# A change to a kernel

A Trainium2 kernel in raw Bass. Each change is traced through the code before it is run; then its result is given, and at the end why.

## The kernel

This version passes the check below. Parts that the changes do not touch are left out, as marked.

~~~python
import math
from contextlib import ExitStack
from dataclasses import dataclass
from typing import Callable
import concourse.bass as bass
from concourse import mybir
F32 = mybir.dt.float32
F16 = mybir.dt.float16
BF16 = mybir.dt.bfloat16
I32 = mybir.dt.int32
U32 = mybir.dt.uint32
ACT = mybir.ActivationFunctionType
# ... lines 13 to 15 left out
P = 128
B, T, D = 16, 100, 256
S = 361
H, DH = 16, 16
KC = D // P
# ... lines 21 to 29 left out
def need(eng, sem, value):
    if not isinstance(value, int) or value > 0:
        eng.wait_ge(sem, value)
# ... lines 33 to 89 left out
class Pool:
    def __init__(self, nc, stage, at, spent=()):
        self.nc, self.stage, self.at = nc, stage, at
        self.spent, self.allocated, self.owned = list(spent), [], []
    def sb(self, name, shape, dt=F32):
        tile = self.nc.alloc_sbuf_tensor_at(f"{self.stage}_{name}", shape, dt, offset=self.at)
        self.at += -(-math.prod(shape[1:]) * BYTES[dt] // 32) * 32
        return tile
    def fresh(self, name):
        self.owned.append(self.nc.alloc_semaphore(f"{self.stage}_{name}"))
        return self.owned[-1]
    def sem(self, name):
        self.allocated.append(self.spent.pop(0) if self.spent else self.fresh(name))
        return self.allocated[-1]
# ... lines 104 to 120 left out
class Constants:
    def __init__(self, nc, m, g_xattn, g_ffn):
        self.ident = m.sb("ident", [P, P])
# ... lines 124 to 128 left out
    def build(self, pool):
        pool.memset(self.ident[:, :], 0.0).then_inc(self.zeroed, 1)
        pool.wait_ge(self.zeroed, 1)
        pool.affine_select(out=self.ident[:, :], in_=self.ident[:, :], compare_op=ALU.not_equal, fill=1.0,
# ... lines 133 to 141 left out
def attend0(nc, m, consts, psum, xs, prep, early, x_in, ctxT, Wq, bq, Wk, bk, Wv, bv, Wo, bo):
    ident, mhalf, tanhg = consts.ident, consts.mhalf, consts.tanhs[:, 0:1]
    GB, NG = 4, B // 4
# ... lines 145 to 197 left out
    def sync(sp):
# ... lines 199 to 205 left out
        def load_x(bs, loaded):
            at = slice(bs[0], bs[-1] + 1)
            sp.dma_start(xs[:, at, :], x_in[at].rearrange("b t d -> t b d")).then_inc(loaded, 16)
# ... lines 209 to 228 left out
    def gpsimd(pool):
# ... lines 230 to 253 left out
        def bias_x(b):
            pool.wait_ge(xhat_ready, b + 1)
            pool.wait_ge(scaled, 1)
            pool.tensor_tensor(xs[:, b, :], xs[:, b, :], bob[0:T, :], ALU.add).then_inc(x_biased, 1)
# ... lines 258 to 280 left out
    def vector(dve):
        measured = [0]
        def moments(bs):
            for b in bs:
                last = dve.bn_stats(stats[:, b, :], xs[:, b, :])
# ... lines 286 to 306 left out
        def normed(b):
            dve.wait_ge(newton_step, 4 * (GROUP_OF[b] + 1))
            need(dve, ready["xT"], b - 1)
            dve.tensor_scalar(xhat[b % 2][:, :], xs[:, b, :], mv[:, b, 0:1], rstd[:, b:b + 1],
# ... lines 311 to 339 left out
        def residual(t):
            dve.wait_ge(ready["out"], t + 1)
            dve.wait_ge(x_biased, t + 1)
            dve.scalar_tensor_tensor(out=xs[:, t, :], in0=ring_bank("out", t)[0:T, 0:D], scalar=tanhg[0:T, 0:1],
                                     in1=xs[:, t, :], op0=ALU.mult, op1=ALU.add).then_inc(x_ready, 1)
        dve.memset(vn[:, :, :, :], 0.0).then_inc(vn_zeroed, 1)
        dve.wait_ge(consts.built, 2)
        strips = ident[:, :].rearrange("p (r x) -> p r x", x=2 * DH)
        dve.tensor_reduce(own[:, 0:1], strips[:, :, 0:DH], XY, ALU.add)
        dve.tensor_reduce(own[:, 1:2], strips[:, :, DH:2 * DH], XY, ALU.add).then_inc(masks_set, 1)
        dve.tensor_copy(identb[:, :], ident[:, :]).then_inc(masks_set, 1)
# ... lines 351 to 369 left out
        dve.tensor_scalar(bob[:, :], bob[:, :], tanhg[:, 0:1], None, ALU.mult).then_inc(scaled, 1)
# ... lines 371 to 408 left out
    def scalar(act):
        def take_xT(b):
            act.wait_ge(ready["xT"], b + 1)
            need(act, ready["query"], b - 1)
            act.activation(xT[b % 2][:, :, :], ring_bank("xT", b)[:, 0:KC * T].rearrange("p (c t) -> p c t", c=KC), ACT.Copy).then_inc(taken["xT"], 1)
# ... lines 414 to 418 left out
        def take_q(b):
# ... lines 420 to 422 left out
            for i in range(KC):
                for a in range(2):
                    last = act.activation(qz[b % 2][:, i, a, :], ring_bank("query", b)[:, i * T:(i + 1) * T], ACT.Identity,
                                          bias=bqm[:, i, a:a + 1], scale=own[:, a:a + 1])
# ... lines 427 to 438 left out
        def take_o(t):
            act.wait_ge(ready["sum"], t + 1)
            need(act, ready["out"], t)
            act.activation(oT[:, :], ring_bank("sum", t)[:, 0:KC * T], ACT.Copy).then_inc(taken["sum"], 1)
# ... lines 443 to 475 left out
    def tensor(pe):
# ... lines 477 to 482 left out
        def transposes(b):
            bank = into("xT", b)
            pe.wait_ge(xhat_ready, b + 1)
            for c in range(KC):
                last = pe.transpose(bank[:, c * T:(c + 1) * T], xhat[b % 2][:, c * P:(c + 1) * P], ident[0:T, 0:T])
# ... lines 488 to 611 left out
        for name, at in ring[-2:]:
# ... lines 613 to 615 left out
class Early:
# ... lines 617 to 663 left out
    def scalar(self, act):
        act.wait_ge(self.rest_loaded, 16 * 7)
        act.activation(self.gexp[:, :], self.gexp[:, :], ACT.Exp, scale=-1.0).then_inc(self.gexp_ready, 1)
# ... lines 667 to 671 left out
    def vector(self, dve):
        own, rowsum, ident = self.own, self.rowsum, self.consts.ident
        strips = ident[:, :].rearrange("p (r x) -> p r x", x=32)
# ... lines 675 to 678 left out
        dve.tensor_reduce(self.lane[:, :], ident[:, :].rearrange("p (r m h) -> p h r m", m=8, h=4)[:, :, :, 0:2], XY, ALU.add).then_inc(self.masks_set, 1)
# ... lines 680 to 704 left out
def attend1(nc, m, consts, psum, xs, prep, early, fed, first, second):
    ident, mhalf, tanhg = consts.ident, consts.mhalf, consts.tanhs[:, 1:2]
    GB, NG = 4, B // 4
# ... lines 708 to 769 left out
    def gpsimd(pool):
# ... lines 771 to 774 left out
        def bias_x(b):
            pool.wait_ge(xhat_ready, b + 1)
            pool.wait_ge(bo_scaled, 1)
            pool.tensor_tensor(xs[:, b, :], xs[:, b, :], bob[0:T, :], ALU.add).then_inc(x_biased, 1)
# ... lines 779 to 805 left out
    def vector(dve):
        def moments(g):
            if g < 2:
                fed.summed(dve, g)
            for b in range(g * GB, (g + 1) * GB):
                last = dve.bn_stats(stats[:, b, :], xs[:, b, :])
# ... lines 812 to 830 left out
        def normed(b):
            dve.wait_ge(newton_step, 4 * (b // GB + 1))
            need(dve, ready["xT"], b - 1)
            dve.tensor_scalar(xhat[b % 2][:, :], xs[:, b, :], mv[:, b, 0:1], rstd[:, b:b + 1],
# ... lines 835 to 882 left out
        def residual(b):
            dve.wait_ge(ready["out"], b + 1)
            dve.wait_ge(x_biased, b + 1)
            dve.scalar_tensor_tensor(out=xs[:, b, :], in0=ring_bank("out", b)[0:T, 0:D], scalar=tanhg[0:T, 0:1],
                                     in1=xs[:, b, :], op0=ALU.mult, op1=ALU.add).then_inc(x_ready, 1)
# ... lines 888 to 946 left out
    def scalar(act):
# ... lines 948 to 952 left out
        def take_xT(b):
            act.wait_ge(ready["xT"], b + 1)
            need(act, ready["value_own"], b - NX + 1)
            act.activation(xT[b % NX][:, :, :], ring_bank("xT", b)[:, 0:KC * T].rearrange("p (c t) -> p c t", c=KC),
                           ACT.Copy).then_inc(taken["xT"], 1)
        def take_own(b):
# ... lines 959 to 962 left out
            for i in range(KC):
                for a in range(2):
                    act.activation(qz[b % NK][:, i, a, :], bank[:, i * T:(i + 1) * T], ACT.Identity, bias=bqm[:, i, a:a + 1], scale=own[:, a:a + 1])
# ... lines 966 to 980 left out
        def take_sum(b, i):
# ... lines 982 to 984 left out
            act.activation(osb[i][b % 2][:, :], ring_bank(name, b)[:, 0:HG * T], ACT.Copy).then_inc(taken[name], 1)
        def take_mixT(b):
            act.wait_ge(ready["mixT"], b + 1)
            need(act, ready["out"], b)
            act.activation(mixT[:, :, :], ring_bank("mixT", b)[:, 0:KC * T].rearrange("p (c t) -> p c t", c=KC), ACT.Copy).then_inc(taken["mixT"], 1)
# ... lines 990 to 1031 left out
    def tensor(pe):
# ... lines 1033 to 1044 left out
        def turn_max(b):
            bank = into("max", b)
            pe.wait_ge(max_done, (b + 1) * UNITS * HALVES)
            pe.transpose(bank[:, 0:T], negmax[b % 2][:, :], ident[0:T, 0:T]).then_inc(ready["max"], 1)
# ... lines 1049 to 1056 left out
        def turn_x(b):
            bank = into("xT", b)
            pe.wait_ge(xhat_ready, b + 1)
            for c in range(KC):
                last = pe.transpose(bank[:, c * T:(c + 1) * T], xhat[b % 2][:, c * P:(c + 1) * P], ident[0:T, 0:T])
# ... lines 1062 to 1125 left out
        def turn_sums(b, i):
# ... lines 1127 to 1129 left out
            for g_ in range(HG):
                last = pe.transpose(bank[0:T, g_ * P:(g_ + 1) * P], osb[i][b % 2][:, g_ * T:(g_ + 1) * T], ident[:, :])
# ... lines 1132 to 1151 left out
        def turn_mix(b):
            bank = into("mixT", b)
            pe.wait_ge(mix_ready, b + 1)
            for c in range(KC):
                last = pe.transpose(bank[:, c * T:(c + 1) * T], mix[:, c * P:(c + 1) * P], ident[0:T, 0:T])
# ... lines 1157 to 1225 left out
        for name, at in ring[-2:]:
# ... lines 1227 to 1231 left out
        self.eng, self.sem, self.n = eng, sem, 0
# ... lines 1233 to 1253 left out
    turn: Callable
    take_turn: Callable
    logits: Callable
    take_logits: Callable
    scale_bias: Callable
    scale_normed: Callable
    add_normed: Callable
    turn_taken: object
    logits_taken: object
    early_tensor: Callable = None
    early_scalar: Callable = None
def experts(nc, m, consts, psum, xs, name, x_out, router, router_b, pack1, pack2, b2, top, ff, shared):
    ident, mhalf, tanhg = consts.ident, consts.mhalf, consts.tanhs[:, 3:4] if shared else consts.tanhs[:, 2:3]
    N, GATHERS, SCATTERS = 3, 6, 4
    E = router.shape[1]
    TOK = B * T
    TILES = (TOK * top + E * (P - 1)) // P
    ALL = -(-TOK // P)
    NT = TILES
    FC = ff // P
    UNIT = 4
    U = FC // UNIT
    B1 = KC * ff
    GB, NG = 4, B // 4
    CB = top * B
    PAD_ROW = TOK * top
    BIG = -3.0e38
    xhat = m.sb("xhat", [T, B, D])
    xhd = nc.dram_tensor(f"{name}_normed", (TOK, D), F32).ap()
    ways = nc.dram_tensor(f"{name}_results", (PAD_ROW + TILES * P, D), F32).ap()
    stats, mv = m.sb("stats", [T, B, 6]), m.sb("mv", [T, B, 2])
    var, r0, newt, rstd = (m.sb(n, [T, B]) for n in ("var", "r0", "newt", "rstd"))
    rw, rb = m.sb("router", [P, KC, E]), m.sb("router_b", [P, E])
    tri, ones = m.sb("tri", [T, T]), m.sb("ones", [T, P])
    cols = m.sb("cols", [P, P])
    steps_of_p = m.sb("steps_of_p", [P, ALL])
    rev = m.sb("rev", [P, E])
    before = m.sb("before", [P, E, E])
    tok = m.sb("tok", [T, B])
    pad_row = m.sb("pad_row", [P, TILES])
    sel, key = m.sb("sel", [T, B, E]), m.sb("key", [T, B, E])
    w_loaded, consts_set, half_set, b2_loaded = (m.sem(n) for n in ("w_loaded", "consts_set", "half_set", "b2_loaded"))
    stats_ready, root_ready, newton_step = m.sem("stats_ready"), m.sem("root_ready"), m.sem("newton_step")
    xhat_ready, xhat_saved = m.sem("xhat_ready"), m.sem("xhat_saved")
    if shared:
        sw1_in, sb1_in, sw2_in, sb2_in = shared
        FS = sw1_in.shape[1] // P
        GT = GB * T
        sw = m.sb("sw", [P, KC * FS * P + FS * D])
        sw1 = sw[:, 0:KC * FS * P].rearrange("p (c f) -> p c f", c=KC)
# ... lines 1304 to 1309 stand in the diff
    else:
        xTr = [m.sb(f"xTr{i}", [P, KC, 2 * T]) for i in range(2)]
        b2all = m.sb("b2", [P, E, D])[:, :, :]
    turned, turn_taken, logits_ready, logits_taken = (m.sem(n) for n in ("turned", "turn_taken", "logits_ready", "logits_taken"))
    norm_steps = [0]
    def turned_in(i):
        return sxT[:, :, i * 2 * T:(i + 1) * 2 * T] if shared else xTr[i % 2][:, :, :]
    def norm_then(dve, instruction):
        instruction.then_inc(newton_step, 1)
        norm_steps[0] += 1
        dve.wait_ge(newton_step, norm_steps[0])
    def load(sp):
        sp.dma_start(rw[:, :, :], router.rearrange("(c p) e -> p c e", p=P)).then_inc(w_loaded, 16)
        if router_b is not None:
            sp.dma_start(rb[:, :], router_b.partition_broadcast(P)).then_inc(w_loaded, 16)
        if shared:
            sp.dma_start(sw1[:, :, :], sw1_in.rearrange("(c p) f -> p c f", p=P)).then_inc(sw_loaded, 16)
            with nc.allow_non_contiguous_dma("one bias a partition"):
                sp.dma_start(sb1[:, :], sb1_in.rearrange("(c p) -> p c", p=P)).then_inc(sw_loaded, 16)
            sp.dma_start(sw2[:, :, :], sw2_in.rearrange("(c p) d -> p c d", p=P)).then_inc(sw_loaded, 16)
            sp.dma_start(sb2[:, :], sb2_in.partition_broadcast(P)).then_inc(sw_loaded, 16)
        else:
            sp.dma_start(b2all, b2.partition_broadcast(P)).then_inc(b2_loaded, 16)
    def fill(pool):
        iota = pool.iota
        imprecise = dict(allow_small_or_imprecise_dtypes=True)
        pool.memset(ones[:, :], 1.0).then_inc(half_set, 1)
        pool.memset(before[:, :, :], 1.0).then_inc(half_set, 1)
        iota(cols[:, :], pattern=[[1, P]], base=0, channel_multiplier=0, **imprecise).then_inc(consts_set, 1)
        iota(steps_of_p[:, :], pattern=[[P, ALL]], base=0, channel_multiplier=0, **imprecise).then_inc(consts_set, 1)
        iota(rev[:, :], pattern=[[-1, E]], base=E, channel_multiplier=0, **imprecise).then_inc(consts_set, 1)
        iota(tok[:, :], pattern=[[T, B]], base=0, channel_multiplier=1, **imprecise).then_inc(consts_set, 1)
        iota(pad_row[:, :], pattern=[[P, TILES]], base=PAD_ROW + TOK, channel_multiplier=1, **imprecise).then_inc(consts_set, 1)
        pool.wait_ge(half_set, 2)
        pool.affine_select(out=tri[:, :], in_=ones[:, 0:T], compare_op=ALU.is_gt, fill=0.0, base=0,
                           pattern=[[1, T]], channel_multiplier=-1).then_inc(consts_set, 1)
        pool.affine_select(out=before[:, :, :], in_=before[:, :, :], compare_op=ALU.is_gt, fill=0.0, base=0,
                           pattern=[[1, E], [-1, E]], channel_multiplier=0).then_inc(consts_set, 1)
    def moments(dve, p):
        at = of_pair(p)
        for b in (2 * p, 2 * p + 1):
            last = dve.bn_stats(stats[:, b, :], xs[:, b, :])
        norm_then(dve, last)
        for b in (2 * p, 2 * p + 1):
            last = dve.bn_aggr(mv[:, b, :], stats[:, b, :])
        norm_then(dve, last)
        dve.tensor_scalar(var[:, at], mv[:, at, 1], EPS, None, ALU.add).then_inc(stats_ready, 1)
    def root(pool, p):
        at = of_pair(p)
        pool.wait_ge(stats_ready, p + 1)
        pool.tensor_tensor(r0[:, at], var[:, at], mhalf[0:T, :].to_broadcast([T, 2]), ALU.pow).then_inc(root_ready, 1)
    def normed(dve, p):
        at = of_pair(p)
# ... lines 1363 to 1365 left out
        norm_then(dve, dve.tensor_tensor(newt[:, at], newt[:, at], var[:, at], ALU.mult))
        norm_then(dve, dve.tensor_scalar(newt[:, at], newt[:, at], -0.5, 1.5, ALU.mult, ALU.add))
        norm_then(dve, dve.tensor_tensor(rstd[:, at], r0[:, at], newt[:, at], ALU.mult))
        for b in (2 * p, 2 * p + 1):
            dve.tensor_scalar(xhat[:, b, :], xs[:, b, :], mv[:, b, 0:1], rstd[:, b:b + 1],
                              ALU.subtract, ALU.mult).then_inc(xhat_ready, 1)
    def keep(sp, p):
        sp.wait_ge(xhat_ready, 2 * p + 2)
        sp.dma_start(xhd[2 * p * T:(2 * p + 2) * T].rearrange("(b t) d -> t b d", t=T), xhat[:, of_pair(p), :]).then_inc(xhat_saved, 16)
    def turn(pe, p, j, banks):
        pe.wait_ge(xhat_ready, 2 * p + 2)
        for c in range(KC):
            last = pe.transpose(banks[:, c, SPARE:SPARE + T], xhat[:, 2 * p + j, c * P:(c + 1) * P], ident[0:T, 0:T])
        last.then_inc(turned, 1)
    def take_turn(act, p, j, banks):
        act.wait_ge(turned, 2 * p + j + 1)
        if not shared:
            need(act, logits_ready, p - 1)
        act.activation(turned_in(p)[:, :, j * T:(j + 1) * T], banks[:, 0:KC, SPARE:SPARE + T], ACT.Copy).then_inc(turn_taken, 1)
    def logits(pe, p, bank):
        pe.wait_ge(w_loaded, 16 if router_b is None else 32)
        pe.wait_ge(turn_taken, 2 * p + 2)
        for j in range(2):
            for c in range(KC):
                last = pe.matmul(bank[0:T, SPARE + j * E:SPARE + (j + 1) * E], turned_in(p)[:, c, j * T:(j + 1) * T], rw[:, c, :],
                                 start=(c == 0), stop=(c == KC - 1))
        last.then_inc(logits_ready, 1)
    def take_logits(act, p, bank):
        act.wait_ge(logits_ready, p + 1)
        raw = sel if router_b is None else key
        act.activation(raw[:, of_pair(p), :], bank[0:T, SPARE:SPARE + 2 * E].rearrange("p (b e) -> p b e", e=E), ACT.Copy).then_inc(logits_taken, 1)
    def scale_bias(act):
        act.wait_ge(sw_loaded, 64)
        act.activation(sb2[:, :], sb2[:, :], ACT.Copy, scale=tanhg[:, 0:1]).then_inc(sb2_ready, 1)
    def scale_normed(act, p):
        act.wait_ge(xhat_ready, 2 * p + 2)
        need(act, base_step, 2 * (p - 1))
        act.activation(scaled_normed[p % 2][:, :, :], xhat[:, of_pair(p), :], ACT.Copy, scale=tanhg[0:T, 0:1]).then_inc(sx_ready, 1)
    def add_normed(pool, p):
        pool.wait_ge(sx_ready, p + 1)
        pool.tensor_tensor(xs[:, of_pair(p), :], xs[:, of_pair(p), :], scaled_normed[p % 2][:, :, :], ALU.add).then_inc(base_step, 1)
        pool.wait_ge(base_step, 2 * p + 1)
        pool.wait_ge(sb2_ready, 1)
        pool.tensor_tensor(xs[:, of_pair(p), :], xs[:, of_pair(p), :], sb2[0:T, :].unsqueeze(1).to_broadcast([T, 2, D]), ALU.add).then_inc(base_step, 1)
    prep = Prepared(load, fill, root, moments, normed, keep, turn, take_turn, logits, take_logits, scale_bias, scale_normed, add_normed,
                    turn_taken, logits_taken)
    def main(m, early=None):
        gates = m.sb("gates", [T, top, B])
        if shared:
# ... lines 1415 to 1420 stand in the diff
            parts = [m.sb(f"ways{i}", [T, GB, D])[:, :, :] for i in range(NG)]
            parts += [xhat[:, g * GB:(g + 1) * GB, :] for g in range(NG)]
        mask = m.sb("mask", [T, B, E])
        rowmax = m.sb("rowmax", [T, B])
        value = m.sb("value", [T, top, B])
        pick = m.sb("pick", [T, top, B, E])
        norm_sum, norm_rec = m.sb("norm_sum", [T, B]), m.sb("norm_rec", [T, B])
        picked = m.sb("picked", [T, top, B, E])
        rank, first = m.sb("rank", [T, CB]), m.sb("first", [T, CB])
        above = m.sb("above", [T, CB, ALL])
        tile_of, lane_of = m.sb("tile_of", [T, CB]), m.sb("lane_of", [T, CB])
        full = m.sb("full", [T, E, ALL])
        tiles_of, start, end = (m.sb(n, [T, E]) for n in ("tiles_of", "start", "end"))
        below = m.sb("below", [T, E, E])
        ranks = m.sb("ranks", [T, B, E])
        running = [m.sb(f"running{i}", [T, B, E]) for i in range(2)]
        in_tile = m.sb("in_tile", [T, CB, TILES], F16)
        tile_vals = m.sb("tile_vals", [T, CB, 2, TILES], F16)
        lane_at = m.at
        in_lane = m.sb("in_lane", [T, CB, P], F16)
        passed = m.sb("passed", [1, TILES, E])
        expert_f = m.sb("expert_f", [1, TILES])
        expert_of = m.sb("expert_of", [1, NT], I32)
        row_f, empty = m.sb("row_f", [P, TILES]), m.sb("empty", [P, TILES])
        from_row, to_row = m.sb("from_row", [P, NT], U32), m.sb("to_row", [P, NT], U32)
        def slots(what, shape, dt=F32):
            return [m.sb(f"{what}{i}", shape, dt) for i in range(N)]
        xT, hT = slots("xT", [P, KC, P]), slots("hT", [P, FC, P])
        xt = [m.sb(f"xt{i}", [P, D]) for i in range(GATHERS)]
        yt = [m.sb(f"yt{i}", [P, D]) for i in range(SCATTERS)]
        w1, w2 = slots("w1_", [P, B1 + FC]), slots("w2_", [P, FC * D])
        if shared:
            spare = Pool(nc, "ex1", lane_at)
            parts = [spare.sb(f"ways{i}", [T, GB, D])[:, :, :] for i in range(2)]
            parts += [xhat[:, g * GB:(g + 1) * GB, :] for g in range(NG)]
            parts += [w[0:T, 0:GB * D].rearrange("p (b d) -> p b d", d=D) for w in w1 + w2]
        PARTS_N = len(parts)
        ps_h, ps_y, ps_t = psum[:, 0:N, :], psum[:, N:2 * N, :], psum[:, 2 * N:2 * N + 2, :]
        route_step, exp_in, exp_out = m.sem("route_step"), m.sem("exp_in"), m.sem("exp_out")
        mask_ready, ranks_ready, onehots_ready, table_ready = (m.sem(n) for n in ("mask_ready", "ranks_ready", "onehots_ready", "table_ready"))
        expert_ready, rows_ready = m.sem("expert_ready"), m.sem("rows_ready")
        w1_in, w2_in = [m.sem(f"w1_in{i}") for i in range(N)], [m.sem(f"w2_in{i}") for i in range(N)]
        gathered = [m.fresh(f"gathered{i}") for i in range(GATHERS)]
        scattered = [m.fresh(f"scattered{i}") for i in range(SCATTERS)]
        xT_ready, xT_taken, h_ready, h_taken = (m.sem(n) for n in ("xT_ready", "xT_taken", "h_ready", "h_taken"))
        y_ready, y_taken = m.sem("y_ready"), m.sem("y_taken")
# ... lines 1467 to 1473 stand in the diff
        def shared_gelu(act, g, fs):
# ... lines 1475 to 1481 stand in the diff
            pe.wait_ge(turn_taken, (g + 1) * GB)
            for f in fs:
                need(pe, sh_taken, g * FS + f - 1)
                for c in range(KC):
                    last = pe.matmul(ps_h[:, f % 2, 0:GT], sw1[:, c, f * P:(f + 1) * P], sxT[:, c, g * GT:(g + 1) * GT],
                                     start=(c == 0), stop=(c == KC - 1))
                last.then_inc(sh_ready, 1)
        def ways_loaded(sp):
            for s in range(SCATTERS):
                sp.wait_ge(scattered[s], 16 * len(range(s, NT, SCATTERS)))
            for i in range(NG * top):
                g, way = i // top, i % top
                row = way * TOK + g * GB * T
                sp.dma_start(parts[i][:, :, :],
                             ways[row:row + GB * T].rearrange("(b t) d -> t b d", t=T)).then_inc(ways_in[i], 16)
        def add_last(pool, g):
            for i in range(g * top, (g + 1) * top):
                b = g * GB + GB - 1
                pool.wait_ge(weighted, i + 1)
                need(pool, last_added, i if i % top else 0)
                pool.tensor_tensor(xs[:, b, :], xs[:, b, :], weighted_row[i % 2][:, :], ALU.add).then_inc(last_added, 1)
        def add_ways(dve, g):
            for i in range(g * top, (g + 1) * top):
                way = i % top
                dve.wait_ge(ways_in[i], 16)
                need(dve, added, i * (GB - 1) if way else 0)
                for j in range(GB - 1):
                    b = g * GB + j
                    dve.scalar_tensor_tensor(out=xs[:, b, :], in0=parts[i][:, j, :], scalar=gates[:, way, b:b + 1], in1=xs[:, b, :],
                                             op0=ALU.mult, op1=ALU.add).then_inc(added, 1)
        def weight_last(act, g):
            for i in range(g * top, (g + 1) * top):
                b = g * GB + GB - 1
                act.wait_ge(ways_in[i], 16)
                need(act, last_added, i - 1)
                act.activation(weighted_row[i % 2][:, :], parts[i][:, GB - 1, :], ACT.Copy,
                               scale=gates[:, i % top, b:b + 1]).then_inc(weighted, 1)
        def summed(eng, g):
            eng.wait_ge(added, (g + 1) * top * (GB - 1))
            eng.wait_ge(last_added, (g + 1) * top)
        def finished(eng):
# ... lines 1523 to 1529 stand in the diff
        done = 0
        for use in CLOSING:
            for b in ((use[1],) if use[0] == "shared" else range(use[1] * GB, (use[1] + 1) * GB)):
                done += 1
                closed[b] = done
        def close(dve):
            count, last_of = 0, [0] * B
            for use in CLOSING:
                if use[0] == "shared":
# ... lines 1539 to 1546 stand in the diff
                    dve.sem_inc(sy_taken, 1)
                else:
                    g, way = use[1:]
                    i = g * top + way
                    dve.wait_ge(ways_in[i], 16)
                    need(dve, added, max(last_of[g * GB:(g + 1) * GB]))
                    for j in range(GB):
                        b = g * GB + j
                        dve.scalar_tensor_tensor(out=xs[:, b, :], in0=parts[i][:, j, :], scalar=gates[:, way, b:b + 1], in1=xs[:, b, :],
                                                 op0=ALU.mult, op1=ALU.add).then_inc(added, 1)
                        count += 1
                        last_of[b] = count
        def store(sp, bs):
            at = slice(bs[0], bs[-1] + 1)
            sp.wait_ge(added, max(closed[at]))
            sp.dma_start(x_out[at].rearrange("b t d -> t b d"), xs[:, at, :]).then_inc(x_stored, 16)
        def sync(sp):
            def expert(t):
                return sp.value_load(expert_of[0:1, t:t + 1], min_val=0, max_val=pack1.shape[0] - 1)
            def load_in(t):
                need(sp, h_ready, (t - N + 1) * U)
                need(sp, h_taken, (t - N + 1) * U)
                sp.dma_start(w1[t % N][:, :], pack1[bass.ds(expert(t), 1)].rearrange("o p n -> p (o n)")).then_inc(w1_in[t % N], 16)
            def load_out(t):
                need(sp, y_ready, t - N + 1)
                sp.dma_start(w2[t % N][:, :], pack2[bass.ds(expert(t), 1)].rearrange("o p n -> p (o n)")).then_inc(w2_in[t % N], 16)
            sp.wait_ge(expert_ready, 1)
            for t in range(-3, NT):
                if live(t + 3):
                    load_in(t + 3)
                if live(t + 2):
                    load_out(t + 2)
                if shared and t == -1:
                    sp.dma_start(b2s, b2.partition_broadcast(P)).then_inc(b2_loaded, 16)
            if shared:
                ways_loaded(sp)
                stores = [range(g * GB, (g + 1) * GB) for g in range(NG - 1)] + [range(B - GB, B - 1), range(B - 1, B)]
                for bs in stores:
                    store(sp, bs)
                sp.wait_ge(x_stored, 16 * len(stores))
        def gpsimd(pool):
            def gather(t):
                need(pool, xT_ready, t - GATHERS + 1)
                pool.indirect_dma_start(xt[t % GATHERS][:, :], None, xhd,
                                        bass.IndirectOffsetOnAxis(from_row[:, t:t + 1], 0)).then_inc(gathered[t % GATHERS], 16)
            def scatter(t):
                pool.wait_ge(y_taken, t + 1)
                pool.indirect_dma_start(ways, bass.IndirectOffsetOnAxis(to_row[:, t:t + 1], 0),
                                        yt[t % SCATTERS][:, :], None).then_inc(scattered[t % SCATTERS], 16)
            def add_shared(n):
                pool.wait_ge(sy_taken, n + 1)
                pool.tensor_tensor(xs[:, n, :], xs[:, n, :], addend[:, n % GB, :], ALU.add).then_inc(base_step, 1)
            if shared:
                pool.wait_ge(base_step, B)
# ... lines 1601 to 1604 left out
            for t in range(-GATHERS, NT + 1):
                if shared and t == 0:
# ... lines 1607 to 1612 left out
        def vector(dve):
# ... lines 1614 to 1617 left out
            def route():
# ... lines 1619 to 1649 left out
                then(dve.tensor_scalar(gates[:, :, :], value[:, :, :], tanhg[0:T, 0:1], None, ALU.mult))
# ... lines 1651 to 1687 left out
                                       cols[0:T, 0:TILES].unsqueeze(1).to_broadcast([T, CB, TILES]), ALU.is_equal))
                for k in range(top):
                    of_k = slice(k * B, (k + 1) * B)
                    dve.tensor_tensor(tile_vals[:, of_k, 0, :], in_tile[:, of_k, :],
                                      tok[:, :].unsqueeze(2).to_broadcast([T, B, TILES]), ALU.mult)
                    then(dve.tensor_scalar(tile_vals[:, of_k, 1, :], in_tile[:, of_k, :], float(k + 1), None, ALU.mult))
                    dve.tensor_tensor(in_lane[:, of_k, :], lane_of[:, of_k].unsqueeze(2).to_broadcast([T, B, P]),
                                      cols[0:T, :].unsqueeze(1).to_broadcast([T, B, P]), ALU.is_equal).then_inc(onehots_ready, 1)
                dve.wait_ge(table_ready, 1)
                token, choice = ps_y[:, 0, 0:TILES], ps_y[:, 0, TILES:2 * TILES]
                then(dve.tensor_scalar(empty[:, :], choice, 0.0, None, ALU.is_equal))
                then(dve.tensor_tensor(empty[:, :], empty[:, :], pad_row[:, :], ALU.mult))
                then(dve.tensor_scalar(row_f[:, :], choice, float(TOK), -float(TOK), ALU.mult, ALU.add))
                then(dve.tensor_tensor(row_f[:, :], row_f[:, :], token, ALU.add))
                then(dve.tensor_copy(from_row[:, 0:NT], token))
                then(dve.tensor_tensor(to_row[:, 0:NT], row_f[:, :], empty[:, :], ALU.add))
                dve.sem_inc(rows_ready, 1)
            def take_xT(t):
                dve.wait_ge(xT_ready, t + 1)
                need(dve, h_ready, (t - N + 1) * U)
                dve.tensor_copy(xT[t % N][:, :, :], ps_t[:, 0, 0:D].rearrange("p (c t) -> p c t", c=KC)).then_inc(xT_taken, 1)
            def take_y(t):
                e = dve.value_load(expert_of[0:1, t:t + 1], min_val=0, max_val=E - 1)
                dve.wait_ge(y_ready, t + 1)
                need(dve, scattered[t % SCATTERS], t // SCATTERS * 16)
                dve.tensor_tensor(yt[t % SCATTERS][:, :], ps_y[:, t % N, 0:D], b2s[:, bass.ds(e, 1), :].rearrange("p o d -> p (o d)"),
                                  ALU.add).then_inc(y_taken, 1)
            route()
            dve.wait_ge(expert_ready, 1)
            for t in range(-1, NT + 1):
                if early is not None and t == 3:
                    early.vector(dve)
                if live(t + 1):
                    take_xT(t + 1)
                if t == 1:
                    dve.wait_ge(b2_loaded, 16)
                if live(t - 1):
                    take_y(t - 1)
            if shared:
                dve.wait_ge(base_step, B + 2 * GB)
                close(dve)
        def scalar(act):
            def hidden_gelu(t):
                for u in range(U):
                    act.wait_ge(h_ready, t * U + u + 1)
                    if u == 0:
                        need(act, y_ready, t - N + 1)
                    for i in range(UNIT):
                        c = u * UNIT + i
# ... lines 1737 to 1747 stand in the diff
                early.scalar(act)
            else:
                act.activation(sel[:, :, :], key[:, :, :], ACT.Exp).then_inc(exp_out, 1)
# ... lines 1751 to 1762 stand in the diff
                pe.wait_ge(gathered[t % GATHERS], (t // GATHERS + 1) * 16)
                need(pe, xT_taken, t)
                for c in range(KC):
                    last = pe.transpose(ps_t[:, 0, c * P:(c + 1) * P], xt[t % GATHERS][:, c * P:(c + 1) * P], ident[:, :])
                last.then_inc(xT_ready, 1)
            def hidden(t):
                pe.wait_ge(w1_in[t % N], (t // N + 1) * 16)
                pe.wait_ge(xT_taken, t + 1)
                for u in range(U):
                    need(pe, h_taken, t * U + u - N + 1)
                    for i in range(UNIT):
                        f = (u * UNIT + i) * P
                        for c in range(KC):
                            last = pe.matmul(ps_h[:, (t * U + u) % N, i * P:(i + 1) * P], w1[t % N][:, c * ff + f:c * ff + f + P],
                                             xT[t % N][:, c, :], start=(c == 0), stop=(c == KC - 1))
                    last.then_inc(h_ready, 1)
            def result(t):
                pe.wait_ge(h_taken, (t + 1) * U)
                need(pe, y_taken, t - N + 1)
                pe.wait_ge(w2_in[t % N], (t // N + 1) * 16)
                for c in range(FC):
                    last = pe.matmul(ps_y[:, t % N, 0:D], hT[t % N][:, c, :], w2[t % N][:, c * D:(c + 1) * D], start=(c == 0), stop=(c == FC - 1))
                last.then_inc(y_ready, 1)
            def rank():
                pe.wait_ge(consts_set, 7)
                pe.wait_ge(mask_ready, 1)
# ... lines 1789 to 1794 stand in the diff
                    need(pe, sy_taken, n - 1)
                    for c in range(FS):
                        last = pe.matmul(shared_bank(n), shT[g % 2][:, c, n % GB * T:(n % GB + 1) * T], sw2[:, c, :],
                                         start=(c == 0), stop=(c == FS - 1))
                    last.then_inc(sy_ready, 1)
            def table():
                for k in range(top):
                    pe.wait_ge(onehots_ready, k + 1)
                    for b in range(B):
                        c = k * B + b
                        last = pe.matmul(ps_y[:, 0, 0:2 * TILES], in_lane[:, c, :], tile_vals[:, c, :, :].rearrange("p v t -> p (v t)"),
                                         start=(c == 0), stop=(c == CB - 1))
                last.then_inc(table_ready, 1)
            if shared:
                shared_hidden(pe, 0, range(FS // 2, FS))
                shared_hidden(pe, 1, range(FS // 2))
            rank()
            if early is not None:
# ... lines 1813 to 1838 stand in the diff
            prep.early_scalar = lambda act: shared_gelu(act, 0, range(FS // 2))
        fed = Fed(ways_loaded, add_last, add_ways, weight_last, summed, finished, drained)
        return Programs(sync, gpsimd, vector, scalar, tensor), fed
    return prep, main
def build(nc, a, out):
    with ExitStack() as ctx:
        base = nc.sbuf_base
        arena = ctx.enter_context(nc.sbuf_tensor("arena", [P, (nc.sbuf_usable_end - base) // 4 - 16], F32))
        psum = ctx.enter_context(nc.psum_tensor("kept_psum", [P, 8, 512], F32))
        kept = Pool(nc, "kept", -(-base // 32) * 32)
        consts = Constants(nc, kept, a["g_xattn"], a["g_ffn"])
        xs = kept.sb("x", [T, B, D])
        top = Pool(nc, "at1", nc.sbuf_usable_end // 32 * 32 - EARLY_BYTES)
        early = Early(nc, top, consts, psum, a["ctxT"], *(a[f"L1_xattn_{n}"] for n in ("Wqkv", "bqkv", "Wqkv_aux", "bqkv_aux", "Wo", "bo", "g")))
        p0 = Pool(nc, "ex0", kept.at)
        prep0, main0 = experts(nc, p0, consts, psum, xs, "ex0", None, a["router0"], None, a["pack0_in"], a["pack0_out"], a["L0_ffn_b2"],
                               2, 1024, None)
        m0 = Pool(nc, "at0", p0.at)
        first0 = attend0(nc, m0, consts, psum, xs, prep0, early, a["x"], a["ctxT"],
                                     *(a[f"L0_xattn_{n}"] for n in ("Wq", "bq", "Wk", "bk", "Wv", "bv", "Wo", "bo")))
        e0 = Pool(nc, "ex0", p0.at)
        second0, fed = main0(e0, early)
        after0 = Handover(kept, "first", m0.allocated)
        after1 = Handover(kept, "second", p0.allocated + e0.allocated)
        p1 = Pool(nc, "ex1", kept.at, p0.allocated + e0.allocated)
        prep1, main1 = experts(nc, p1, consts, psum, xs, "ex1", out, a["L1_ffn_gW"], a["L1_ffn_gb"], a["pack1_in"], a["pack1_out"], a["L1_ffn_rb2"],
                               3, 512, [a[f"L1_ffn_{n}"] for n in ("sW1", "sb1", "sW2", "sb2")])
        m1 = Pool(nc, "at1", p1.at, m0.allocated)
        first1 = attend1(nc, m1, consts, psum, xs, prep1, early, fed, after0, after1)
        e1 = Pool(nc, "ex1", p1.at, p1.spent + m1.spent)
        second1, _ = main1(e1)
        leave = Programs(after0.leave, after0.clear, after0.leave, after0.leave, after0.leave)
        run(nc, first0, leave, second0, first1, second1)
        nc.clear_and_free_semaphores([sem for m in (kept, top, p0, m0, e0, p1, m1, e1) for sem in m.owned])
        nc.all_engine_barrier()
def packed(np, w1, w2, b1):
    e, _, f = w1.shape
    return (np.concatenate([w1.reshape(e, KC, P, f).transpose(0, 2, 1, 3).reshape(e, P, KC * f),
                            b1.reshape(e, f // P, P).transpose(0, 2, 1)], axis=2),
            w2.reshape(e, f // P, P, D).transpose(0, 2, 1, 3).reshape(e, P, f // P * D))
def by_strip(w):
    lead = w.shape[:-1]
    n = len(lead)
    return w.reshape(*lead, 4, KC, 2, DH).transpose(*range(n), n + 1, n, n + 2, n + 3).reshape(*lead, D)
def kernel(**inputs):
    import numpy as np
    import concourse.bacc as bacc
    from concourse.bass_utils import run_bass_kernel_spmd as run
    a = {k: np.asarray(v) for k, v in inputs.items()}
    laid = {k: v for k, v in a.items() if k.startswith(("x", "g_", "L0_xattn", "L1_xattn"))}
# ... lines 1889 to 1908 left out
~~~

## The check

Each version is built for the chip and then run in the instruction-level simulator with its race detector on. The run must end, and the outputs must be finite and agree with the reference within bounds. A version can fail by a data race, a semaphore race, a deadlock, NaN or inf, wrong values, a read of memory that it has not written, or a refusal by the build. The simulator fills memory that was never written with NaN and refuses most reads of bytes that still belong to an earlier tile.

## Change 1, to the kernel above

~~~diff
--- before.py
+++ after.py
@@ -1304,6 +1304,7 @@
         sw2 = sw[:, KC * FS * P:].rearrange("p (c d) -> p c d", d=D)
         sb1, sb2 = m.sb("sb1", [P, FS]), m.sb("sb2", [P, D])
         sxT = m.sb("sxT", [P, KC, TOK])
+        scaled_at = m.at
         scaled_normed = [m.sb(f"scaled_normed{i}", [T, 2, D]) for i in range(2)]
         sw_loaded, sh_ready, sh_taken, sy_ready, sy_taken, sx_ready, base_step, sb2_ready = (
             m.sem(n) for n in ("sw_loaded", "sh_ready", "sh_taken", "sy_ready", "sy_taken", "sx_ready", "base_step", "sb2_ready"))
@@ -1415,6 +1416,7 @@
             shT = [m.sb(f"shT{i}", [P, FS, GT]) for i in range(2)]
             addend = m.sb("addend", [T, GB, D])
             b2s = m.sb("b2", [P, E, D])[:, :, :]
+            syT = Pool(nc, "ex1", scaled_at).sb("syT", [P, KC, GT])
         else:
             b2s = b2all
             weighted_row = [m.sb(f"weighted{i}", [T, D]) for i in range(2)]
@@ -1467,7 +1469,13 @@
         ways_in = [m.sem(f"ways_in{i}") for i in range(PARTS_N)]
         added, x_stored = m.sem("added"), m.sem("x_stored")
         weighted, last_added = m.sem("weighted"), m.sem("last_added")
+        syT_ready, syT_taken = m.sem("syT_ready"), m.sem("syT_taken")
+        LONG = 3 if shared else 0
+        def long_bank(c):
+            return (ps_h[:, 2, 0:GT], ps_t[:, 1, 0:GT])[c]
         def shared_bank(n):
+            if n < LONG * GB:
+                return (ps_t[0:T, 0, 0:D], ps_t[0:T, 1, 0:D], ps_h[0:T, 2, 0:D], ps_t[0:T, 0, 0:D])[n % GB]
             return (ps_h[0:T, 2, 0:D], ps_t[0:T, 1, 0:D])[n % 2]
         def live(t):
             return 0 <= t < NT
@@ -1475,7 +1483,7 @@
             for f in fs:
                 act.wait_ge(sh_ready, g * FS + f + 1)
                 if f == 0:
-                    need(act, sy_ready, (g - 1) * GB)
+                    need(act, syT_ready, g - 1)
                 act.activation(shT[g % 2][:, f, :], ps_h[:, f % 2, 0:GT], ACT.Gelu, bias=sb1[:, f:f + 1]).then_inc(sh_taken, 1)
         def shared_hidden(pe, g, fs):
             pe.wait_ge(sw_loaded, 64)
@@ -1523,7 +1531,7 @@
             summed(eng, NG - 1)
         def drained(pe):
             pe.wait_ge(y_taken, NT)
-        CLOSING = ([("shared", n) for n in range(2 * GB, 2 * GB + 3)] + [("way", 0, 0), ("way", 0, 1), ("shared", 3 * GB - 1), ("way", 0, 2)]
+        CLOSING = ([("way", 0, 0), ("way", 0, 1)] + [("shared", n) for n in range(2 * GB, 3 * GB)] + [("way", 0, 2)]
                    + [("way", g, k) for g in (1, 2) for k in range(top)] + [("way", 3, 0), ("shared", 3 * GB), ("way", 3, 1), ("way", 3, 2)]
                    + [("shared", n) for n in range(3 * GB + 1, B)])
         closed = [0] * B
@@ -1539,8 +1547,11 @@
                     n = use[1]
                     dve.wait_ge(sy_ready, n + 1)
                     need(dve, added, last_of[n])
-                    dve.scalar_tensor_tensor(out=xs[:, n, :], in0=shared_bank(n), scalar=tanhg[0:T, 0:1], in1=xs[:, n, :],
-                                             op0=ALU.mult, op1=ALU.add).then_inc(added, 1)
+                    if n < LONG * GB:
+                        dve.tensor_tensor(xs[:, n, :], shared_bank(n), xs[:, n, :], ALU.add).then_inc(added, 1)
+                    else:
+                        dve.scalar_tensor_tensor(out=xs[:, n, :], in0=shared_bank(n), scalar=tanhg[0:T, 0:1], in1=xs[:, n, :],
+                                                 op0=ALU.mult, op1=ALU.add).then_inc(added, 1)
                     count += 1
                     last_of[n] = count
                     dve.wait_ge(added, count)
@@ -1737,11 +1748,17 @@
                         last = act.activation(hT[t % N][:, c, :], ps_h[:, (t * U + u) % N, i * P:(i + 1) * P], ACT.Gelu,
                                               bias=w1[t % N][:, B1 + c:B1 + c + 1])
                     last.then_inc(h_taken, 1)
+            def shared_turn(g):
+                act.wait_ge(syT_ready, g + 1)
+                act.wait_ge(base_step, B)
+                need(act, sy_ready, g * GB)
+                for c in range(KC):
+                    act.activation(syT[:, c, :], long_bank(c), ACT.Copy, scale=tanhg[:, 0:1]).then_inc(syT_taken, 1)
             def shared_take(g):
                 for n in range(g * GB, (g + 1) * GB):
                     act.wait_ge(sy_ready, n + 1)
                     need(act, base_step, B + n - GB + 1 if n >= GB else 0)
-                    act.activation(addend[:, n % GB, :], shared_bank(n), ACT.Copy, scale=tanhg[0:T, 0:1]).then_inc(sy_taken, 1)
+                    act.activation(addend[:, n % GB, :], shared_bank(n), ACT.Copy).then_inc(sy_taken, 1)
             act.wait_ge(exp_in, 1)
             if router_b is None:
                 act.activation(norm_rec[:, :], norm_sum[:, :], ACT.Exp).then_inc(exp_out, 1)
@@ -1751,12 +1768,18 @@
             if shared:
                 shared_gelu(act, 0, range(FS // 2, FS))
                 shared_gelu(act, 1, range(FS))
+                shared_turn(0)
+                shared_gelu(act, 2, range(2))
                 shared_take(0)
-                shared_gelu(act, 2, range(FS))
+                shared_gelu(act, 2, range(2, FS - 2))
+                shared_turn(1)
+                shared_gelu(act, 2, range(FS - 2, FS - 1))
                 shared_take(1)
+                shared_gelu(act, 2, range(FS - 1, FS))
             for t in range(NT):
                 hidden_gelu(t)
             if shared:
+                shared_turn(2)
                 shared_gelu(act, 3, range(FS))
         def tensor(pe):
             def turn(t):
@@ -1789,6 +1812,22 @@
                 by_lane = mask[:, :, :].rearrange("p b e -> p (b e)")
                 pe.matmul(ps_y[0:T, 1, 0:B * E], tri[:, :], by_lane, start=True, stop=True)
                 pe.matmul(ps_y[0:T, 2, 0:B * E], ones[:, 0:T], by_lane, start=True, stop=True).then_inc(ranks_ready, 1)
+            def shared_long(g):
+                pe.wait_ge(sh_taken, (g + 1) * FS)
+                need(pe, sy_taken, g * GB)
+                need(pe, syT_taken, g * KC)
+                for c in range(KC):
+                    for f in range(FS):
+                        last = pe.matmul(long_bank(c), sw2[:, f, c * P:(c + 1) * P], shT[g % 2][:, f, :], start=(f == 0), stop=(f == FS - 1))
+                last.then_inc(syT_ready, 1)
+            def shared_turned(g):
+                pe.wait_ge(syT_taken, (g + 1) * KC)
+                for n in range(g * GB, (g + 1) * GB):
+                    if n % GB == GB - 1:
+                        pe.wait_ge(sy_taken, g * GB + 1)
+                    for c in range(KC):
+                        last = pe.transpose(shared_bank(n)[:, c * P:(c + 1) * P], syT[:, c, n % GB * T:(n % GB + 1) * T], ident[:, :])
+                    last.then_inc(sy_ready, 1)
             def shared_result(g):
                 pe.wait_ge(sh_taken, (g + 1) * FS)
                 for n in range(g * GB, (g + 1) * GB):
@@ -1813,26 +1852,32 @@
                 early.tensor(pe)
             if shared:
                 shared_hidden(pe, 1, range(FS // 2, FS))
-                shared_result(0)
-                shared_hidden(pe, 2, range(FS))
+                shared_long(0)
+                shared_hidden(pe, 2, range(2))
+                shared_turned(0)
+                shared_hidden(pe, 2, range(2, FS - 2))
             table()
             if early is not None:
                 early.tensor_done(pe)
             if shared:
-                shared_result(1)
+                shared_long(1)
+                shared_hidden(pe, 2, range(FS - 2, FS - 1))
+                shared_turned(1)
+                shared_hidden(pe, 2, range(FS - 1, FS))
                 pe.wait_ge(sh_taken, 3 * FS)
+                pe.wait_ge(sy_taken, 2 * GB)
             for t in range(-1, NT + 1):
                 if live(t + 1):
                     turn(t + 1)
-                if shared and t == 2:
-                    pe.wait_ge(sy_taken, 2 * GB)
                 if live(t):
                     hidden(t)
                 if live(t - 1):
                     result(t - 1)
             if shared:
-                shared_result(2)
-                shared_hidden(pe, 3, range(FS))
+                shared_long(2)
+                shared_hidden(pe, 3, range(2))
+                shared_turned(2)
+                shared_hidden(pe, 3, range(2, FS))
                 shared_result(3)
         if shared:
             prep.early_tensor = lambda pe: shared_hidden(pe, 0, range(FS // 2))
~~~

### Trace

1. Hunks in order.
- `scaled_at` records the SBUF offset of the two `scaled_normed` tiles.
- `syT` [P, KC, GT] is placed at that offset.
- Semaphores `syT_ready` and `syT_taken`, `LONG`, `long_bank`, and `shared_bank` for n < 12 (banks 6, 7, 2, 6) are added.
- `shared_gelu` waits on `syT_ready` instead of `sy_ready`.
- `CLOSING` is reordered for group 2. `close` adds unscaled for n < 12.
- `shared_turn` is added, and `shared_take` drops its scale.
- The ACT order changes.
- `shared_long` and `shared_turned` are added on PE.
- The PE order changes, and `wait_ge(sy_taken, 2 * GB)` moves ahead of the expert loop.

2. Shapes and space. GT = 4*100 = 400, so `syT` takes 2*400*4 = 3200 bytes a partition. The `scaled_normed` pair takes 2*(2*256*4) = 4096, so `syT` stays inside it, and arena growth is zero. The name `ex1_syT` is new. `scaled_at` is set and used only where `shared` holds.

3. Who still reads the aliased bytes? Pool reads `scaled_normed` in the first add of `add_normed`. Each pair makes two `base_step` increments: 8 pairs give 16 = B. `shared_turn` does `act.wait_ge(base_step, B)` before writing. The earlier writes are ACT's own, each followed by a Pool read through `sx_ready`. This closes the alias.

4. Operands of `shared_long`. lhsT `sw2[:, f, c*P:(c+1)*P]` is K=128, M=128. rhs `shT[g % 2][:, f, :]` is [128, 400]. The output is [128, 400] fp32 = 1600 bytes, inside one bank. It sums over f and gives output channel by token. The two chains use banks 2 and 7, one open group in each. All 128 partitions of both banks are written, so `syT` is fully written before it is read. The transpose takes `syT` [128, 100] with `ident` [128, 128] and writes [100, 128] at column c*P. Both chunks of a bank are transposes and accumulate nothing, so a cleared written-bit does no harm.

5. Scaling. ACT scales `syT` by `tanhg[:, 0:1]` over 128 partitions. `scale_bias` already uses the same operand on a [P, D] tile. Groups 0 and 1 then copy unscaled and Pool adds. Group 2 uses `dve.tensor_tensor` with one PSUM input and one SBUF input, which the Trainium skill's PSUM page allows. Group 3 (n >= 12) still goes through `shared_result` with the multiply by `tanhg`. Each token is scaled once.

6. First use of bank 6 in `shared_turned(0)`. Could an attention or router reader remain? `rank()` precedes it and waits on `mask_ready`. The mask needs the router logits of all batches, which need every `xhat` and so every attention residual. The body of `route` and the ring drain are left out, but this dataflow orders the old readers.

7. Group 0 by hand. PE `shared_long(0)` waits `sh_taken` FS and raises `syT_ready` to 1. Hidden 2 with f = 0, 1 needs `sh_taken` 2FS-1 and 2FS; ACT finished group 1 before `shared_turn(0)`. ACT raises `syT_taken` to 2. PE then transposes n = 0, 1, 2 into banks 6, 7, 2; the last two held the long products, which are already read. n = 3 returns to bank 6 and waits `sy_taken` >= 1, raised by ACT's take of n = 0. ACT reaches that take after gelu 2 f = 0, 1, whose matmuls PE issued before `shared_turned(0)`. No cycle.

8. Group 1. PE long(1) waits `sy_taken` 4 and `syT_taken` 2, so banks 2, 7 and 6 are free. ACT turn(1) needs `sy_ready` 4: all transposes of old `syT` are complete. PE f = FS-2 needs `sh_taken` 3FS-3, meaning f = FS-4 is taken, which holds. Turned(1) waits `syT_taken` 4. n = 7 waits `sy_taken` 5, and ACT's take of n = 4 needs `base_step` 17, Pool's add of n = 0. Pool's add placement is partly left out. The adds needed wait only on `sy_taken` values already reached. If the rows come first, `rows_ready` needs only `table()`, which precedes long(1), and the first six gathers have no `xT_ready` wait. The printed lines show no cycle.

9. FS. The splits are `range(2)`, `range(2, FS - 2)`, `FS-2`, `FS-1`. For FS = 4 the second is empty, and for FS = 8 it is 2..5; both cover each f once, in the same order on PE and ACT. FS = 2 would break, but its value comes from an input whose shape is not printed.

10. shT reuse. Gelu of g = 2 overwrites `shT[0]` after `syT_ready` >= 1, and g = 3 overwrites `shT[1]` after >= 2. Only `shared_long(g-2)` reads those tiles, and its increment sits on its last matmul; the tensor engine page says matmuls complete in program order. The weaker wait suffices.

11. Entry to the experts. `turn(0)` writes bank 6, now used by n = 4 and 7. The moved wait `sy_taken` 8 comes before it. Hidden uses banks 0, 1, 2: `sh_taken` 3FS and `sy_taken` 8 release them. ACT reaches `sy_taken` 8 without expert work. The old placement at t == 2 would have been late for bank 6; the new one is early enough.

12. Group 2 after the experts. Bank 2 was last read by ACT in an expert gelu; `result(NT-1)` waits all `h_taken`. Bank 6 was last read by DVE `take_xT`; `hidden(NT-1)` waits `xT_taken` NT. Long(2) then turned(2) runs as before: n = 11 waits `sy_taken` 9. DVE raises it after ways (0,0), (0,1) and shared 8. The ways depend on scatters of experts already issued, not on PE's later work. `sem_inc(sy_taken)` follows `wait_ge(added, count)`, so the read is complete.

13. Group 3. `shared_result` uses bank 2 for n = 12 with `sy_taken` 11 (n = 10 read), and bank 7 for n = 13 with 12 (n = 9 read). n = 14 waits 13. `shared_hidden(3)` f = 2 waits on ACT gelu f = 0 (`sh_taken` 3FS+1), which ACT issues after turn(2). No cycle. Ways (3,0) precede shared 12, as before.

14. `CLOSING` counts. Old and new each hold shared 8..15 once and 12 ways, so the total is 8 + 48 = 56. `closed` is recomputed from the list. Way (0,2) needs `last_of` = 8 and group 2's ways need the counts of shared 8..11; both follow from the list.

15. Semaphores. `e0` takes two more, never raised for the unshared layer. They join the spent list, and `e1` draws two more. The net is two extra. The total cannot be formed, since attention allocations are left out. `need(act, syT_ready, -1)` in the early gelu of g = 0 emits nothing, so no reused semaphore is touched early.

16. Weighing. No fault is found. The riskiest access is the bank 6 traffic, transposes n = 3, 7, 11 over a bank still being read and the expert `turn(0)` after it. It is closed by `pe.wait_ge(sy_taken, g * GB + 1)` and the hoisted `pe.wait_ge(sy_taken, 2 * GB)`. What remains is the unseen Pool order, FS and the semaphore total. The forecast is a pass.

Verdict before the run: it passes the check (chance of passing: 86 in 100).

### Result

The version passed the check. It also gave the right result on a Trainium2 chip.

## Why change 1 passed

A near version deadlocked:

~~~text
DeadlockException: Deadlock detected!
simulate(): machine quiescent with 29 timeline(s) still parked — deadlock:
  core 0 I-10176: parked on SemWait { wait: SyncWait { sync_type: semaphore, id: 129, ant_name: Some("ex0_logits_taken"), wait_mode: sem_ge_imm, wait_value: Some(4), wait_reg: None }, receive_overhead_ns: 8 }
  core 0 I-1512: parked on SemWait { wait: SyncWait { sync_type: semaphore, id: 213, ant_name: Some("ex0_ways_in4"), wait_mode: sem_ge_imm, wait_value: Some(1), wait_reg: None }, receive_overhead_ns: 0 }
[cut]
~~~

From that version to this one:

~~~diff
--- before.py
+++ after.py
@@ -1484,5 +1484,5 @@
                 act.wait_ge(sh_ready, g * FS + f + 1)
                 if f == 0:
-                    need(act, sy_ready, (g - 1) * GB)
+                    need(act, syT_ready, g - 1)
                 act.activation(shT[g % 2][:, f, :], ps_h[:, f % 2, 0:GT], ACT.Gelu, bias=sb1[:, f:f + 1]).then_inc(sh_taken, 1)
         def shared_hidden(pe, g, fs):
~~~

The tightest point is the handoff around group 0. PE issues `shared_long(0)`, hidden 2 for f = 0 and 1, then `shared_turned(0)`. ACT issues `shared_turn(0)`, `shared_gelu(act, 2, range(2))`, then `shared_take(0)`. PE raises `sy_ready` to 4 only after n = 3, and before n = 3 it runs `pe.wait_ge(sy_taken, g * GB + 1)`, that is 1. Only `shared_take(0)` supplies that.

With the near version's `need(act, sy_ready, (g - 1) * GB)`, the g = 2 gelu waits for 4 while standing ahead of that take. ACT and PE then wait on each other. The two parked waits printed have values 4 and 1. Their names, `ex0_logits_taken` and `ex0_ways_in4`, fit ex0 semaphores reused by ex1 through `Pool(..., p0.allocated + e0.allocated)`. Counting the `m.sem` calls in order, `p1` draws `ex0_logits_taken` for `sy_ready`, so the first printed wait is `sy_ready` at least 4. `sy_taken` draws `ex0_route_step`, whose wait is not among the printed lines. `ex0_ways_in4` goes to the second layer's expert `h_ready`; its wait for 1 is an expert-loop wait held up behind the stopped PE, not part of the cycle. The message does not name the engines.

`need(act, syT_ready, g - 1)` asks for 1, which `shared_long(0)` raises before any turning. It still protects `shT[0]`: `shared_long(0)` is the last reader of group 0's hidden values, and its increment sits on the last matmul. The deciding rule comes from the code: a wait must not need an increment that depends on a later instruction of its own queue. That matmuls complete in program order is the Trainium skill's TensorE page.

The trace in hindsight. The forecast was right. Steps 7 and 10 decide it together: step 7 puts ACT's take after gelu 2, and step 10 gives that gelu's wait as `syT_ready` at least 1. Step 7 says "No cycle" without naming that wait, and step 10 tests it only for overwriting `shT`, not for the cycle the old wait would close. Steps 6, 8, 9 and 15 rested partly on left-out lines: the ring drain and `route` body, Pool's placement of the adds, FS, and the semaphore total. The pass settles that none of these broke the build or the simulated run; the chip result was right as well.

To carry over. When a producer is split into a long product and a later turning step with its own back-wait, move each buffer-reuse wait to the last real reader. Then check that no wait placed ahead of a consumer in its queue needs an increment that this consumer must first enable.
